# A change to a kernel

A Trainium2 kernel in raw Bass. Each change is traced through the code before it is run; then its result is given, and at the end why.

## The inputs

From the reference program:

~~~python
kernel_name = 'mk_xattn_ffn_d4_seqx_r4_4601e8'
~~~

The reference program's inputs, by name, type and shape:

~~~text
x: float32 [8, 512, 256]
ctx_1024: float32 [8, 512, 256]
mask_BxS2_if0: int32 [8, 512]
mask_Bx1x1xS2_bf1: bool [8, 1, 1, 512]
L0_xattn_Wk: float32 [256, 256]
L0_xattn_bk: float32 [256]
L0_xattn_Wv: float32 [256, 256]
L0_xattn_bv: float32 [256]
L0_xattn_Wq: float32 [256, 256]
L0_xattn_bq: float32 [256]
L0_xattn_Woff: float32 [80, 256]
L0_xattn_boff: float32 [80]
L0_xattn_Wo: float32 [256, 256]
L0_xattn_bo: float32 [256]
L0_ffn_router_w: float32 [256, 14]
L0_ffn_w1: float32 [14, 256, 512]
L0_ffn_b1: float32 [14, 512]
L0_ffn_w2: float32 [14, 512, 256]
L0_ffn_b2: float32 [14, 256]
L1_xattn_Wq: float32 [256, 256]
L1_xattn_bq: float32 [256]
L1_xattn_Wk: float32 [256, 256]
L1_xattn_bk: float32 [256]
L1_xattn_Wv: float32 [256, 256]
L1_xattn_bv: float32 [256]
L1_xattn_Wo: float32 [256, 256]
L1_xattn_bo: float32 [256]
L1_ffn_w1: float32 [1024, 256]
L1_ffn_b1: float32 [1024]
L1_ffn_w2: float32 [256, 1024]
L1_ffn_b2: float32 [256]
L2_xattn_W_Q: float32 [256, 1024]
L2_xattn_W_K: float32 [256, 1024]
L2_xattn_W_V: float32 [256, 1024]
L2_xattn_W_O: float32 [1024, 256]
L2_ffn_W_r: float32 [256, 256]
L2_ffn_W_k: float32 [256, 256]
L2_ffn_W_v: float32 [256, 256]
L2_ffn_mu_r: float32 [256]
L2_ffn_mu_k: float32 [256]
L3_xattn_Wq: float32 [256, 256]
L3_xattn_bq: float32 [256]
L3_xattn_Wk: float32 [256, 256]
L3_xattn_bk: float32 [256]
L3_xattn_Wv: float32 [256, 256]
L3_xattn_bv: float32 [256]
L3_xattn_Wo: float32 [256, 256]
L3_xattn_bo: float32 [256]
L3_ffn_g1: float32 [256]
L3_ffn_w_qkv: float32 [256, 768]
L3_ffn_w_o: float32 [256, 256]
L3_ffn_g2: float32 [256]
L3_ffn_w_router: float32 [256, 8]
L3_ffn_w1: float32 [8, 256, 512]
L3_ffn_w2: float32 [8, 512, 256]
~~~

## The kernel

This version passes the check below. Parts that the changes do not touch are left out, as marked.

~~~python
from contextlib import ExitStack
import concourse.bass as bass
from concourse import mybir
F32 = mybir.dt.float32
BF16 = mybir.dt.bfloat16
I32 = mybir.dt.int32
U32 = mybir.dt.uint32
ACT = mybir.ActivationFunctionType
ALU = mybir.AluOpType
AX_X = mybir.AxisListType.X
P = 128
B, S, D = 8, 512, 256
QT = S // P
TILES = B * QT
DK = D // P
# ... lines 16 to 32 left out
        self.nT = sb("normed_T", [P, DK, B * S])
# ... lines 34 to 49 left out
def batch_cols(b):
    return bass.ds(b * S, S)
# ... lines 52 to 73 left out
def norm_stage(nc, C, keep=None, gain=None, layer=True, src=None):
    src = C.x if src is None else src
    uid = C.n
    with ExitStack() as ctx:
# ... lines 78 to 85 left out
        turned = [ctx.enter_context(nc.psum_tensor(f"turned{i}_{uid}", [P, S], F32)) for i in range(2 * DK)]
# ... lines 87 to 89 left out
        with nc.Block() as block:
# ... lines 91 to 156 left out
            def _(act):
                for n in range(norms):
                    rms = gain is not None and n == norms - 1
                    act.wait_ge(var_ready, n + 1)
                    nc.scalar.activation(std[:], sq[:], ACT.Sqrt, bias=C.eps[:, int(rms):int(rms) + 1]).then_inc(std_ready, 1)
# ... lines 162 to 176 left out
def wide_attention_stage(nc, C, w):
    uid = C.n
    HD, HG = 64, 2
    G = H // HG
    U = HG * QT
    with ExitStack() as ctx:
# ... lines 183 to 187 left out
        w_g = {m: sb(f"w_{m}_group", [P, DK, P]) for m in "qk"}
# ... lines 189 to 197 left out
        ps_p, ps_s, ps_t = psum("ps_proj", 2), psum("ps_scores", 2), psum("ps_turned", 2)
# ... lines 199 to 206 left out
        def steps(eng, project, first, second, group, output, vector=False):
            project(0, 0, 0)
            for s in range(2):
                first(0, 0, 0, s)
            def units(b, g, u, following):
                for s in range(U):
                    if s == U - 2 and following is not None and not vector:
                        project(*following, 1 - u)
                    if vector:
                        second(b, g, u, s)
                    if s < U - 2:
                        first(b, g, u, s + 2)
                    elif following is not None:
                        first(*following, 1 - u, s + 2 - U)
                    if not vector:
                        second(b, g, u, s)
                if vector and following is not None:
                    project(*following, 1 - u)
                group(b, g, u)
            def batch(b, last):
                with eng.Fori(0, G // 2 - 1) as pair:
                    for u in range(2):
                        units(b, pair * 2 + u, u, (b, pair * 2 + (u + 1)))
                units(b, G - 2, 0, (b, G - 1))
                units(b, G - 1, 1, None if last else (b + 1, 0))
                output(b)
            with eng.Fori(0, B - 1) as b:
                batch(b, False)
            batch(B - 1, True)
        none = lambda *a: None
        with nc.Block() as block:
# ... lines 238 to 243 left out
            def _(pool):
                pool.wait_ge(weights, 64)
                with pool.Fori(0, B) as b:
                    pool.wait_ge(v_projected, b * G)
                    nc.gpsimd.tensor_copy(kv_chunk[:], C.ctxT[:, :, batch_cols(b)]).then_inc(kv_staged, 1)
# ... lines 249 to 253 left out
            def _(pe):
                pe.wait_ge(weights, 64)
                def project(b, g, u):
                    n = b * G + g
                    pe.wait_ge(w_staged, (n + 1) * 2)
                    pe.wait_ge(qk_ready, n)
                    if not isinstance(b, int) or b:
                        pe.wait_ge(out_taken, (b - 1 if isinstance(g, int) and g == 0 else b) * QT)
                    pe.wait_ge(kv_staged, b + 1)
                    for i in range(DK):
                        nc.tensor.matmul(ps_p[0][:], w_g["q"][:, i, :], C.nT[:, i, batch_cols(b)], start=(i == 0),
                                         stop=(i == DK - 1))
                    for i in range(DK):
                        ins = nc.tensor.matmul(ps_p[1][:], w_g["k"][:, i, :], kv_chunk[:, i, :], start=(i == 0),
                                               stop=(i == DK - 1))
                    ins.then_inc(projected, 1)
                    pe.wait_ge(v_ready, n)
                    for t in range(QT):
                        for i in range(DK):
                            ins = nc.tensor.matmul(ps_v[:, t * P:(t + 1) * P], kv_chunk[:, i, t * P:(t + 1) * P],
                                                   w_all["v"][:, i, bass.ds(g * P, P)], start=(i == 0), stop=(i == DK - 1))
                    ins.then_inc(v_projected, 1)
# ... lines 276 to 302 left out
                def output(b):
                    pe.wait_ge(heads_copied, (b + 1) * G)
                    pe.wait_ge(qk_ready, (b + 1) * G + (0 if isinstance(b, int) else 1))
                    for t in range(QT):
                        pe.wait_ge(out_taken, b * QT + max(t - 1, 0))
                        for c in range(G):
                            ins = nc.tensor.matmul(ps_p[t % 2][:, :D], headsT[:, c, t * P:(t + 1) * P], wo[:, c, :],
                                                   start=(c == 0), stop=(c == G - 1))
                        ins.then_inc(out_ready, 1)
                steps(pe, project, first, second, group, output)
            @block.scalar
            def _(act):
                def project(b, g, u):
                    act.wait_ge(projected, b * G + g + 1)
                    nc.scalar.activation(q[u][:], ps_p[0][:], ACT.Copy, scale=float(HD) ** -0.5)
                    nc.scalar.activation(k[u][:], ps_p[1][:], ACT.Copy)
                    act.drain().then_inc(qk_ready, 1)
# ... lines 320 to 324 left out
                def second(b, g, u, s):
# ... lines 326 to 329 left out
                    nc.scalar.activation(probsT[h][:, :, t * P:(t + 1) * P],
                                         ps_t[s % 2][:].rearrange("p (c q) -> p c q", c=QT), ACT.Copy).then_inc(copied, 1)
                def group(b, g, u):
                    n = b * G + g
                    act.wait_ge(summed, n + 1)
                    nc.scalar.activation(headsT[:, bass.ds(g, 1), :].rearrange("p g t -> p (g t)") if not isinstance(g, int)
                                         else headsT[:, g, :], ps_o[:], ACT.Copy).then_inc(heads_copied, 1)
                steps(act, project, first, second, group, none)
            @block.vector
            def _(dve):
                def project(b, g, u):
                    dve.wait_ge(v_projected, b * G + g + 1)
                    nc.vector.tensor_copy(v[u][:], ps_v[:].rearrange("p (t c) -> p t c", t=QT)).then_inc(v_ready, 1)
# ... lines 343 to 355 left out
                def output(b):
                    for t in range(QT):
                        dve.wait_ge(out_ready, b * QT + t + 1)
                        x_tile = C.x[:, b * QT + t, :]
                        nc.vector.tensor_tensor(x_tile, x_tile, ps_p[t % 2][:, :D], ALU.add).then_inc(out_taken, 1)
# ... lines 361 to 368 left out
def channel_mix_stage(nc, C, w):
    with ExitStack() as ctx:
        sb, psum = stage_tensors(nc, ctx, C.n)
        wr, wk, wv = (sb(n, [P, DK, D]) for n in ("w_r", "w_k", "w_v"))
        mu, rest = sb("mu", [P, 2, DK]), sb("one_less_mu", [P, 2, DK])
# ... lines 374 to 380 left out
        with nc.Block() as block:
            @block.sync
            def _(sp):
                for to, of in ((wr, w["r"]), (wk, w["k"]), (wv, w["v"])):
                    sp.dma_start(to[:], of.rearrange("(c p) n -> p c n", p=P)).then_inc(weights, 16)
                sp.dma_start(mu[:], w["mu"]).then_inc(weights, 16)
            @block.vector
            def _(dve):
# ... lines 389 to 392 left out
                with dve.Fori(0, B // 2) as pair:
                    for u in range(2):
# ... lines 395 to 406 left out
                        for c in range(DK):
                            dve.wait_ge(k_ready, b * DK + c + 1)
                            bank = ps_k[u * DK + c]
# ... lines 410 to 456 left out
def router_stage(nc, C, w, experts, share, capacity=None, add=None):
    E, N = experts, TILES * experts
    BITS = 30
    with ExitStack() as ctx:
# ... lines 461 to 474 left out
            before, zeros = sb("before", [P, E, TILES]), sb("zeros", [P, TILES])
# ... lines 476 to 478 left out
        turned, taken, less_max, exp_ready = C.sem("turned"), C.sem("taken"), C.sem("less_max"), C.sem("exp_ready")
# ... lines 480 to 487 left out
        with nc.Block() as block:
            @block.sync
            def _(sp):
                for to, of in loads:
                    sp.dma_start(to[:], of).then_inc(weights, 16)
# ... lines 493 to 496 left out
            def _(act):
                act.wait_ge(zeroed, 1)
                with act.Fori(0, B // 2) as pair:
                    for u in range(2):
                        b = pair * 2 + u
                        act.wait_ge(logitsT_ready, b + 1)
                        nc.scalar.activation(logitsT[:E, u, :], ps_l[u][:E, :], ACT.Copy).then_inc(logitsT_copied, 1)
# ... lines 504 to 506 left out
            def _(pe):
                pe.wait_ge(weights, 16 * len(loads))
                with pe.Fori(0, B // 2) as pair:
                    for u in range(2):
# ... lines 511 to 517 left out
                        pe.wait_ge(taken, pair * 2)
# ... lines 519 to 531 left out
            def _(dve):
                dve.wait_ge(weights, 16 * len(loads))
                with dve.Fori(0, B // 2) as pair:
                    for u in range(2):
                        b = pair * 2 + u
                        dve.wait_ge(turned, b + 1)
                        nc.vector.tensor_copy(logits[:, bass.ds(b * QT, QT), :],
                                              ps_t[u][:].rearrange("p (t e) -> p t e", t=QT)[:, :, :E]).then_inc(taken, 1)
# ... lines 540 to 621 left out
def quantised_stage(nc, C, w):
    F = 1024
    FK = F // P
    with ExitStack() as ctx:
# ... lines 626 to 662 left out
        def bias(dve, b, scale, inv, tmp):
# ... lines 664 to 671 left out
        with nc.Block() as block:
# ... lines 673 to 685 left out
            def _(dve):
# ... lines 687 to 703 left out
                nc.vector.tensor_reduce(top[:], C.nT[:].rearrange("p c t -> p (c t)"), AX_X, ALU.max).then_inc(top_ready, 1)
# ... lines 705 to 763 left out
            def _(act):
                act.wait_ge(w_turned, 1)
                nc.scalar.activation(w1T[:, 0, :], ps_w[0][:], ACT.Copy).then_inc(w_copied, 1)
                act.wait_ge(w_turned, 2)
                nc.scalar.activation(w1T[:, 1, :], ps_w[0][:], ACT.Copy).then_inc(w_copied, 1)
                for i in range(2):
                    act.wait_ge(w_turned, 3 + i)
                    nc.scalar.activation(w2T[:, 4 * i:4 * i + 4, :].rearrange("p c d -> p (c d)"), ps_w[0][:],
                                         ACT.Copy).then_inc(w_copied, 1)
                act.wait_ge(n_scaled, 1)
                for c in range(DK):
                    with act.Fori(0, B // 2) as pair:
                        for u in range(2):
                            b = pair * 2 + u
                            act.wait_ge(n_ready, pair * 2 + c * B)
                            nc.scalar.activation(relu_n[:, u, :], C.nT[:, c, batch_cols(b)], ACT.Relu,
                                                 scale=r_in[:, 0:1]).then_inc(relu_ready, 1)
                act.wait_ge(scales_ready, 1)
                with act.Fori(0, B) as b:
                    for f in range(FK):
# ... lines 784 to 788 left out
                        nc.scalar.activation(relu_h[:, f % 2, :], ps_h[f % 4][:], ACT.Relu, scale=q_scale[:, f:f + 1],
                                             bias=q_bias[:, f:f + 1]).then_inc(relu2_ready, 1)
            @block.tensor
            def _(pe):
# ... lines 793 to 808 left out
                def hidden(b, f, ready):
# ... lines 810 to 812 left out
                    ins.then_inc(ready, 1)
# ... lines 814 to 844 left out
def deformable_stage(nc, C, w):
    HD, ROWS = D // H, S + 1
    N = H * NK
    HALF = H // 2
    NH = HALF * NK
    PAIR = 4 * HD
    with ExitStack() as ctx:
# ... lines 852 to 855 left out
        bkv, bq, bo = sb("b_kv", [P, 2 * D]), sb("b_q", [P, D]), sb("b_o", [P, D])
# ... lines 857 to 900 left out
        with nc.Block() as block:
            @block.sync
            def _(sp):
                for to, of in loads:
                    sp.dma_start(to[:], of).then_inc(loaded, 16)
# ... lines 906 to 910 left out
                with sp.Fori(0, B // 2) as pair:
                    for u in range(2):
                        b = pair * 2 + u
                        sp.wait_ge(kv_taken, (b + 1) * QT)
                        for t in range(QT):
                            for ahead in range(2):
                                sp.dma_start(table_of(u, ahead)[t * P:(t + 1) * P],
# ... lines 918 to 943 left out
            def _(act):
                act.wait_ge(loaded, 16 * len(loads))
                def prepare(b):
                    act.wait_ge(q_ready, b * QT)
                    act.wait_ge(kv_ready, b * QT)
                    nc.scalar.activation(kv_chunk[:], C.ctxT[:, :, batch_cols(b)], ACT.Copy)
                    nc.scalar.activation(n_chunk[:], C.nT[:, :, batch_cols(b)], ACT.Copy)
                    act.drain().then_inc(staged, 1)
                    for c in range(DK):
                        act.wait_ge(qT_ready, b * DK + c + 1)
                        nc.scalar.activation(qT[:, c, :], ps_qT[c][:], ACT.Identity, bias=bq_col[:, c:c + 1]) \
                            .then_inc(qT_taken, 1)
                def batch(b, more):
                    for half in range(2 * QT):
                        act.wait_ge(shifted, b * (2 * QT) + half + 1)
                        nc.scalar.activation(score[:], score[:], ACT.Exp).then_inc(exp_ready, 1)
                        if more and half == QT - 1:
# ... lines 961 to 966 left out
            def _(pe):
# ... lines 968 to 971 left out
                def headsT_before(b):
                    return 0 if isinstance(b, int) and b == 0 else (b - 1) * DK
# ... lines 974 to 1004 left out
                def output(b):
                    for c in range(DK):
                        pe.wait_ge(sampled, b + 1)
                        for t in range(QT):
                            ins = nc.tensor.transpose(ps_qT[c][:, t * P:(t + 1) * P], heads[:, t, c * P:(c + 1) * P],
                                                      C.ident[:])
                        ins.then_inc(headsT_turned, 1)
                    for t in range(QT):
                        pe.wait_ge(headsT_copied, (b + 1) * DK)
                        pe.wait_ge(out_taken, b * QT + t)
                        for c in range(DK):
                            ins = nc.tensor.matmul(ps_o[0][:, :D], headsT[:, c, t * P:(t + 1) * P], wo[:, c, :],
                                                   start=(c == 0), stop=(c == DK - 1))
                        ins.then_inc(out_ready, 1)
                prepare(0)
                with pe.Fori(0, B - 1) as b:
                    prepare(b + 1)
                    output(b)
                output(B - 1)
            @block.vector
            def _(dve):
# ... lines 1026 to 1037 left out
                def prepare(b, u, n):
                    now = bass.ds(b, 1)
                    dve.wait_ge(table_written[u], n * (32 * QT))
                    for t in range(QT):
# ... lines 1042 to 1044 left out
                        nc.vector.tensor_tensor(q[u][:, t, :], ps_q[t % 2][:, :D], bq[:], ALU.add).then_inc(q_taken, 1)
# ... lines 1046 to 1056 left out
                    nc.vector.tensor_scalar(whole[:], pos[:], inv_length[:, now], ROUND, ALU.mult, ALU.add)
                    dve.drain()
                    nc.vector.tensor_scalar(whole[:], whole[:], -ROUND, neg_length[:, now], ALU.add, ALU.mult)
# ... lines 1060 to 1062 left out
                    nc.vector.tensor_scalar(over[:], pos[:], 0.0, length[:, now], ALU.is_lt, ALU.mult)
# ... lines 1064 to 1072 left out
                    nc.vector.tensor_tensor(whole[:], whole[:], over[:], ALU.subtract)
                    dve.drain()
                    nc.vector.tensor_tensor(pos[:], pos[:], whole[:], ALU.subtract)
# ... lines 1076 to 1081 left out
                def batch(b, u, n, more):
                    for t in range(QT):
                        tile = b * QT + t
                        for half in range(2):
# ... lines 1086 to 1088 left out
                            by = lambda m: m[u][:, t, own].unsqueeze(2).broadcast_to([P, NH, 2 * HD])
                            nc.vector.tensor_tensor(lo[:], pairs[:, :, :2 * HD], by(w_lo), ALU.mult)
                            nc.vector.tensor_tensor(hi[:], pairs[:, :, 2 * HD:], by(w_hi), ALU.mult)
# ... lines 1092 to 1105 left out
                            nc.vector.tensor_tensor(score[:], score[:], per_head, ALU.subtract)
# ... lines 1107 to 1121 left out
                        if t + 2 < QT or more:
                            nc.vector.tensor_copy(index_tile[t % 2][:], index[:, (t + 2) % QT, :]).then_inc(index_ready, 1)
                        if t == 1 and more:
# ... lines 1125 to 1146 left out
def stacked_attention_stage(nc, C, w, cross=True, causal=False, rope=False, biased=False, masked=False, res=None):
    res = C.x if res is None else res
    uid = C.n
    HD = D // H
    HH, HQ = H // DK, H // DK // 2
    U = HQ * QT
    BLOCKS = {"q": ((0, 0, 3, True), (3, 1, 2, True), (5, 2, 1, True)),
              "k": ((0, 0, 3, False), (3, 0, 2, False), (5, 0, 1, False))}
    MAX_PARTS = 2
    MAX_ROW = 6 * HD + int(masked)
    ROWS = MAX_ROW + MAX_PARTS
    VW = SLOT
    scale = float(HD) ** -0.5
    kvT = C.ctxT if cross else C.nT
    USES0, USES1 = (3, 2) if rope else (2, 1)
    STACKS = 6 + int(masked)
    with ExitStack() as ctx:
        sb, psum = stage_tensors(nc, ctx, uid)
        names = ["q", "k", "v"] + (["q_swap", "k_swap"] if rope else [])
        W = {m: sb(f"w_{m}", [P, DK, D]) for m in names}
        wo = sb("w_o", [P, DK, D])
        kv_chunk = sb("kv_chunk", [P, DK, S])
        full = {m: sb(f"{m}_full", [P, S]) for m in "qk"}
        rest = sb("rest", [P, S])
        parts = {m: sb(f"{m}_parts", [P, 3, S], BF16) for m in "qk"}
        stack = {m: [sb(f"{m}_stack{c}", [P, HH, S], BF16) for c in range(DK)] for m in "qk"}
        v = [sb(f"v{c}", [P, QT, HH, VW]) for c in range(DK)]
        parts_dram = {m: [nc.dram_tensor(f"{m}_parts_dram{c}_{uid}", [3, HD, HH, S], BF16, kind="Internal").ap()
                          for c in range(DK)] for m in "qk"}
# ... lines 1176 to 1182 left out
        if rope:
            cos, sin = sb("cos", [P, S]), sb("sin", [P, S])
            turn = sb("turn", [P, S])
        if biased:
            bq, bk = sb("b_q", [P, DK]), sb("b_k", [P, DK])
# ... lines 1188 to 1194 left out
        ps_p, ps_s, ps_t = psum("ps_proj", 2), psum("ps_scores", 2), psum("ps_scores_T", 2)
# ... lines 1196 to 1198 left out
        q_projected, k_projected, v_projected = C.sem("q_projected"), C.sem("k_projected"), C.sem("v_projected")
        taken0, taken1, v_ready = C.sem("bank0_taken"), C.sem("bank1_taken"), C.sem("v_ready")
        full_ready, q_split, k_split = C.sem("full_ready"), C.sem("q_split"), C.sem("k_split")
        written = [C.sem(f"parts_written{c}") for c in range(DK)]
# ... lines 1203 to 1205 left out
        scored_T, exp_done, roped = C.sem("scored_T"), C.sem("exp_done"), C.sem("roped")
# ... lines 1207 to 1211 left out
        if rope:
            loads += [(cos, w["cos"]), (sin, w["sin"])]
        if biased:
            loads += [(bq, w["bq"]), (bk, w["bk"]),
# ... lines 1216 to 1221 left out
            return (t + 1) * P if causal else S
        def first_query(t):
            return t * P if causal else 0
        def turns(b, g):
# ... lines 1226 to 1248 stand in the diff
            batch(B - 1, True)
        with nc.Block() as block:
            @block.sync
            def _(sp):
                for to, of in loads:
                    sp.dma_start(to[:], of).then_inc(weights, 16)
# ... lines 1255 to 1273 stand in the diff
                    sp.wait_ge(written[c], writes)
                    for m in "qk":
                        for row, part, n, over in BLOCKS[m]:
                            rows = stack[m][c][row * HD:(row + n) * HD, own, :]
                            of = parts_dram[m][c][part:part + n if not over else part + 1, :, own, :] \
                                .rearrange("i d h t -> i d (h t)")
                            if over:
                                of = of.broadcast_to([n, HD, HQ * S])
                            sp.dma_start(rows, of).then_inc(stacked[g], 16)
# ... lines 1283 to 1289 stand in the diff
                    if ahead is not None:
                        quads = sp.snap(ahead[0] * 4 + ahead[1] + 1)
                    if now is None:
                        stack_quad(0, ahead[1], 96)
                        stack_quad(0, ahead[1] + 2, 96)
                    elif not (isinstance(now[0], int) and now[0] == B - 1):
                        sp.wait_ge(scored_T, done)
                        stack_quad(now[0] + 1, now[1], writes)
                    if ahead is not None:
                        c, x = ahead[1] // 2, ahead[1] % 2
                        sp.wait_ge(max_split, quads)
                        for i in range(MAX_PARTS):
                            sp.dma_start(stack["q"][c][MAX_ROW + i:MAX_ROW + i + 1, x * HQ:(x + 1) * HQ, :],
                                         max_parts[x][:, i, :]).then_inc(max_stacked[x], 16)
                none = lambda *a: None
                steps(sp, project, none, quad, none)
# ... lines 1306 to 1326 stand in the diff
                pe.wait_ge(prepared, 1)
                pe.wait_ge(cleared, 10)
                pe.sem_inc(summed, 1)
                def matmuls(bank, m, c, rhs, done):
                    for i in range(DK):
                        ins = nc.tensor.matmul(bank[:], W[m][:, i, c * P:(c + 1) * P], rhs(i), start=(i == 0),
# ... lines 1333 to 1354 stand in the diff
                    for t in range(QT):
                        for i in range(DK):
                            ins = nc.tensor.matmul(ps_p[0][:, t * P:(t + 1) * P], kv_chunk[:, i, t * P:(t + 1) * P],
                                                   W["v"][:, i, c * P:(c + 1) * P], start=(i == 0), stop=(i == DK - 1))
                    ins.then_inc(v_projected, 1)
# ... lines 1360 to 1395 left out
                def turn_outputs(b, g):
                    m = b * 4 + g
                    pe.wait_ge(copied, m + 1)
                    pe.wait_ge(max_split, turns(b, g))
                    pe.wait_ge(normalised, m)
# ... lines 1401 to 1407 stand in the diff
                        if ahead is not None:
# ... lines 1409 to 1414 stand in the diff
                        m = ahead[0] * 4 + ahead[1]
                        pe.wait_ge(maxed, (m + 1) * U + 1)
                        if now is not None:
                            pe.wait_ge(normalised, now[0] * 4 + now[1])
                        pe.wait_ge(max_split, m)
                        nc.tensor.transpose(ps_m[:, :P], neg_max[ahead[1] % 2][:], C.ident[:]).then_inc(max_turned, 1)
                    if now is not None:
                        sums(*now, QT - 1)
                def output(b, at0, at1):
                    taken = (taken0, taken1)
                    turn_outputs(b, 3)
                    for c in range(DK):
                        pe.wait_ge(taken[c], (at0, at1)[c])
                        pe.wait_ge(normalised, (b + 1) * 4)
                        for t in range(QT):
                            ins = nc.tensor.transpose(ps_p[c][:, t * P:(t + 1) * P], heads[:, t, c * P:(c + 1) * P],
                                                      C.ident[:])
                        ins.then_inc(turned, 1)
                    for t in range(QT):
                        pe.wait_ge(headsT_ready, b + 1)
                        pe.wait_ge(taken[t % 2], (at0, at1)[t % 2] + 1 + t // 2)
                        for c in range(DK):
                            ins = nc.tensor.matmul(ps_p[t % 2][:, :D], headsT[:, c, t * P:(t + 1) * P], wo[:, c, :],
                                                   start=(c == 0), stop=(c == DK - 1))
                        ins.then_inc(out_ready, 1)
                none = lambda *a: None
                steps(pe, project, values, quad, output)
            @block.scalar
# ... lines 1443 to 1470 stand in the diff
                    m = b * 4 + g
                    for u in range(U):
                        i, h = u // HQ, u % HQ
                        act.wait_ge(scored_T, m * U + u + 1)
                        if h == 0:
                            act.wait_ge(summed, m * QT + i)
                        q0 = first_query(i)
# ... lines 1478 to 1483 stand in the diff
                        act.wait_ge(turned, b * DK + c + 1)
                        nc.scalar.activation(headsT[:, c, :], ps_p[c][:], ACT.Copy).then_inc((taken0, taken1)[c], 1)
                    act.drain().then_inc(headsT_ready, 1)
                none = lambda *a: None
                steps(act, project, none, quad, output)
            @block.vector
            def _(dve):
                dve.wait_ge(weights, 16 * len(loads))
                if masked:
                    nc.vector.tensor_scalar(mask[:], mask_in[:], 1.0, -NEG, ALU.subtract, ALU.mult)
                if biased:
                    nc.vector.tensor_scalar(bq[:], bq[:], scale, None, ALU.mult)
# ... lines 1496 to 1499 left out
                for c in range(DK):
                    for m in "qk":
                        nc.vector.memset(stack[m][c][6 * HD:6 * HD + 4], 1.0).then_inc(cleared, 1)
                    nc.vector.memset(v[c][:, :, :, HD + 1:], 0.0).then_inc(cleared, 1)
                    nc.vector.memset(v[c][:, :, :, HD:HD + 1], 1.0).then_inc(cleared, 1)
# ... lines 1505 to 1523 stand in the diff
                    if biased:
                        by = bv[:, c * P:(c + 1) * P].rearrange("p (h d) -> p h d", h=HH).unsqueeze(1) \
                            .broadcast_to([P, QT, HH, HD])
                        nc.vector.tensor_tensor(v[c][:, :, :, :HD], of, by, ALU.add).then_inc(v_ready, 1)
                    else:
                        nc.vector.tensor_copy(v[c][:, :, :, :HD], of).then_inc(v_ready, 1)
                    dve.drain().then_inc(taken0, 1)
                def normalise(b, g):
                    dve.wait_ge(outs_turned, b * 4 + g + 1)
                    of = ps_m[:].rearrange("p (t h w) -> p t h w", h=HQ, t=QT)
                    nc.vector.reciprocal(recip[:], of[:, :, :, HD])
                    dve.drain()
# ... lines 1536 to 1542 stand in the diff
                        b, g = ahead
                        m, x = b * 4 + g, g % 2
                        for h in range(HQ):
                            for t in range(QT):
# ... lines 1547 to 1552 stand in the diff
                        dve.wait_ge(max_stacked[x], (b * DK + g // 2) * (16 * MAX_PARTS))
                        nc.vector.tensor_copy(max_parts[x][:, 0, :], ps_m[:U, :P])
                        dve.drain()
                        nc.vector.tensor_tensor(max_parts[x][:, 1, :], ps_m[:U, :P], max_parts[x][:, 0, :], ALU.subtract)
                        dve.drain().then_inc(max_split, 1)
                def output(b, at0, at1):
                    normalise(b, 3)
                    for t in range(QT):
                        dve.wait_ge(out_ready, b * QT + t + 1)
                        x_tile = res[:, b * QT + t, :]
                        taken = (taken0, taken1)[t % 2]
                        if biased:
                            nc.vector.tensor_tensor(added[:], ps_p[t % 2][:, :D], bo[:], ALU.add).then_inc(taken, 1)
                            dve.drain()
                            nc.vector.tensor_tensor(x_tile, x_tile, added[:], ALU.add)
                            dve.drain()
                        else:
                            nc.vector.tensor_tensor(x_tile, x_tile, ps_p[t % 2][:, :D], ALU.add).then_inc(taken, 1)
                steps(dve, project, values, quad, output)
    C.end_stage()
def sparse_experts_stage(nc, C, weights, experts, share, func, R, SLOTS, picks, lower, b2=None):
# ... lines 1574 to 1578 left out
    WIDTH = W1 + W2 + (FK if b2 is not None else 0)
    with ExitStack() as ctx:
# ... lines 1581 to 1599 left out
        b2_e = [sb(f"b2_{u}", [P, D]) for u in range(2)] if b2 is not None else None
# ... lines 1601 to 1616 left out
        PER_W = 16 * (2 if b2 is not None else 1)
# ... lines 1618 to 1620 left out
        with nc.Block() as block:
# ... lines 1622 to 1643 left out
            def _(pool):
# ... lines 1645 to 1665 left out
                def fetch(s, u):
# ... lines 1667 to 1671 left out
                    if b2 is not None:
# ... lines 1673 to 1695 left out
            def _(pe):
                pe.wait_ge(loaded, 16)
                pe.wait_ge(marked, 1)
                of = marks[:].rearrange("p e t -> p (e t)")
                nc.tensor.matmul(ps_h[0][:, :N], below[:], of, start=True, stop=True)
                nc.tensor.matmul(ps_h[1][:, :N], C.ones[:], of, start=True, stop=True).then_inc(counted, 1)
# ... lines 1702 to 1713 left out
                def turn(s, u, n):
# ... lines 1715 to 1720 left out
                def slot(s, u, n, more):
# ... lines 1722 to 1729 left out
                    if more:
                        turn(s + 1, 1 - u, n + u)
# ... lines 1732 to 1738 left out
                turn(0, 0, 0)
# ... lines 1740 to 1745 left out
            def _(act):
                with act.Fori(0, B // 2) as pair:
                    for u in range(2):
                        b = pair * 2 + u
                        act.wait_ge(scattered[u], pair * (16 * QT * picks))
                        for t in range(QT):
                            act.wait_ge(turned, b * QT + t + 1)
                            nc.scalar.activation(rows[u][:, t, :], ps_x[t % 2][:, :D], ACT.Copy).then_inc(copied, 1)
                def copy_in(s, u):
                    act.wait_ge(in_turned, s + 1)
                    for c in range(DK):
                        nc.scalar.activation(slot_T[u][:, c, :], ps_x[c][:, :R_ROWS], ACT.Copy).then_inc(in_copied, 1)
                def slot(s, u, n, more):
                    act.wait_ge(w_got[u], (n + 1) * PER_W)
                    act.wait_ge(out_ready, n * (2 * R))
                    for f in range(FK):
                        act.wait_ge(hid_ready, s * FK + f + 1)
                        nc.scalar.activation(hidden[u][:, f, :], ps_h[f][:, :R_ROWS], func,
                                             bias=w_e[u][:, W1 + W2 + f:W1 + W2 + f + 1] if b2 is not None else 0.0) \
                            .then_inc(hid_acted, 1)
                    if more:
# ... lines 1767 to 1774 left out
            def _(dve):
# ... lines 1776 to 1840 left out
                with dve.Fori(0, B // 2) as pair:
                    for u in range(2):
                        b = pair * 2 + u
                        dve.wait_ge(turned, pair * (2 * QT))
                        nc.vector.tensor_copy(chunk[u][:], C.nT[:, :, batch_cols(b)]).then_inc(chunk_ready, 1)
# ... lines 1846 to 1873 left out
def build(nc, d, stages=None):
    with ExitStack() as ctx:
        C = Core(nc, ctx, d)
# ... lines 1877 to 1904 left out
        steps = {
# ... lines 1906 to 1978 left out
~~~

## The check

Each version is built for the chip and then run in the instruction-level simulator with its race detector on. The run must end, and the outputs must be finite and agree with the reference within bounds. A version can fail by a data race, a semaphore race, a deadlock, NaN or inf, wrong values, a read of memory that it has not written, or a refusal by the build. The simulator fills memory that was never written with NaN and refuses most reads of bytes that still belong to an earlier tile.

## Change 1, to the kernel above

~~~diff
--- before.py
+++ after.py
@@ -1226,23 +1226,25 @@
             return min(b * 4 + g + 3, B * 4) if isinstance(b, int) else b * 4 + g + 3
         def steps(eng, project, values, quad, output):
             for c in range(DK):
-                project(0, c, USES0 * c, USES1 * c)
+                for m in "qk":
+                    project(0, c, USES0 * c, USES1 * c, m)
                 values(0, c, USES0 * c)
-            quad(None, (0, 0))
-            quad(None, (0, 1))
+            quad(None, (0, 0), {})
+            quad(None, (0, 1), {})
             def batch(b, last):
                 more = 0 if last else 1
                 per0, per1 = DK * USES0 + 3, DK * USES1 + 3
                 at0, at1 = DK * USES0 + b * per0, DK * USES1 + b * per1
-                for c in range(DK):
-                    if more:
-                        project(b + 1, c, at0 + c * USES0, at1 + c * USES1)
-                    for x in range(2):
-                        g = 2 * c + x
-                        ahead = (b, g + 2) if g < 2 else ((b + 1, g - 2) if more else None)
-                        quad((b, g), ahead)
-                    if more:
-                        values(b + 1, c, at0 + c * USES0)
+                for g in range(4):
+                    c = g // 2
+                    uses0, uses1 = at0 + c * USES0, at1 + c * USES1
+                    if not more:
+                        beside = {}
+                    elif g % 2 == 0:
+                        beside = {3: lambda: project(b + 1, c, uses0, uses1, "q"), 7: lambda: project(b + 1, c, uses0, uses1, "k")}
+                    else:
+                        beside = {3: lambda: values(b + 1, c, uses0)}
+                    quad((b, g), (b, g + 2) if g < 2 else ((b + 1, g - 2) if more else None), beside)
                 output(b, at0 + more * DK * USES0, at1 + more * DK * USES1)
             with eng.Fori(0, B - 1) as b:
                 batch(b, False)
@@ -1255,19 +1257,15 @@
                 sp.wait_ge(cleared, 10)
                 if masked:
                     sp.wait_ge(prepared, 1)
-                def project(b, c, at0, at1):
+                def project(b, c, at0, at1, m):
                     before = sp.to_reg(b * (16 * STACKS))
                     halves = sp.to_reg(b * DK + c + 1)
-                    sp.wait_ge(q_split, halves)
-                    if not (isinstance(b, int) and b == 0):
+                    sp.wait_ge(q_split if m == "q" else k_split, halves)
+                    if m == "q" and not (isinstance(b, int) and b == 0):
                         sp.wait_ge(stacked[2 * c], before)
                         sp.wait_ge(stacked[2 * c + 1], before)
-                    for m in "qk":
-                        if m == "k":
-                            sp.wait_ge(k_split, halves)
-                        for i in range(3):
-                            sp.dma_start(parts_dram[m][c][i].rearrange("d h t -> h d t"), parts[m][:, i, :]) \
-                                .then_inc(written[c], 16)
+                    for i in range(3):
+                        sp.dma_start(parts_dram[m][c][i].rearrange("d h t -> h d t"), parts[m][:, i, :]).then_inc(written[c], 16)
                 def stack_quad(b, g, writes):
                     c, x = g // 2, g % 2
                     own = slice(x * HQ, (x + 1) * HQ)
@@ -1283,7 +1281,9 @@
                     if masked:
                         sp.dma_start(stack["k"][c][6 * HD:6 * HD + 1, own, :],
                                      mask[:, batch_cols(b)].unsqueeze(1).broadcast_to([1, HQ, S])).then_inc(stacked[g], 16)
-                def quad(now, ahead):
+                def quad(now, ahead, beside):
+                    for work in beside.values():
+                        work()
                     if now is not None:
                         done = sp.snap((now[0] * 4 + now[1] + 1) * U)
                         writes = sp.snap((now[0] + 2) * 96)
@@ -1306,21 +1306,23 @@
             @block.gpsimd
             def _(pool):
                 pool.wait_ge(weights, 16 * len(loads))
-                def project(b, c, at0, at1):
-                    if c == 0:
+                def project(b, c, at0, at1, m):
+                    if c == 0 and m == "q":
                         pool.wait_ge(v_projected, b * DK)
                         nc.gpsimd.tensor_copy(kv_chunk[:], kvT[:, :, batch_cols(b)]).then_inc(kv_staged, 1)
                     n = b * DK + c
-                    for m, split in (("q", q_split), ("k", k_split)):
-                        pool.wait_ge(full_ready, 2 * n + (1 if m == "q" else 2))
-                        nc.gpsimd.tensor_tensor(rest[:], full[m][:], parts[m][:, 0, :], ALU.subtract)
-                        pool.drain()
-                        nc.gpsimd.tensor_copy(parts[m][:, 1, :], rest[:])
-                        pool.drain()
-                        nc.gpsimd.tensor_tensor(parts[m][:, 2, :], rest[:], parts[m][:, 1, :], ALU.subtract)
-                        pool.drain().then_inc(split, 1)
+                    pool.wait_ge(full_ready, 2 * n + (1 if m == "q" else 2))
+                    nc.gpsimd.tensor_tensor(rest[:], full[m][:], parts[m][:, 0, :], ALU.subtract)
+                    pool.drain()
+                    nc.gpsimd.tensor_copy(parts[m][:, 1, :], rest[:])
+                    pool.drain()
+                    nc.gpsimd.tensor_tensor(parts[m][:, 2, :], rest[:], parts[m][:, 1, :], ALU.subtract)
+                    pool.drain().then_inc(q_split if m == "q" else k_split, 1)
+                def quad(now, ahead, beside):
+                    for work in beside.values():
+                        work()
                 none = lambda *a: None
-                steps(pool, project, none, none, none)
+                steps(pool, project, none, quad, none)
             @block.tensor
             def _(pe):
                 pe.wait_ge(weights, 16 * len(loads))
@@ -1333,22 +1335,19 @@
                                                stop=(i == DK - 1))
                     if done is not None:
                         ins.then_inc(done, 1)
-                def project(b, c, at0, at1):
-                    of_n = lambda i: C.nT[:, i, batch_cols(b)]
-                    of_kv = lambda i: kvT[:, i, batch_cols(b)]
-                    pe.wait_ge(taken0, at0)
+                def project(b, c, at0, at1, m):
+                    cols = C.nT if m == "q" else kvT
+                    of = lambda i: cols[:, i, batch_cols(b)]
+                    ready = q_projected if m == "q" else k_projected
+                    use = int(m == "k")
                     if rope:
-                        pe.wait_ge(taken1, at1)
-                        matmuls(ps_p[0], "q", c, of_n, None)
-                        matmuls(ps_p[1], "q_swap", c, of_n, q_projected)
-                        pe.wait_ge(taken0, at0 + 1)
-                        pe.wait_ge(taken1, at1 + 1)
-                        matmuls(ps_p[0], "k", c, of_kv, None)
-                        matmuls(ps_p[1], "k_swap", c, of_kv, k_projected)
+                        pe.wait_ge(taken0, at0 + use)
+                        pe.wait_ge(taken1, at1 + use)
+                        matmuls(ps_p[0], m, c, of, None)
+                        matmuls(ps_p[1], m + "_swap", c, of, ready)
                     else:
-                        matmuls(ps_p[0], "q", c, of_n, q_projected)
-                        pe.wait_ge(taken1, at1)
-                        matmuls(ps_p[1], "k", c, of_kv, k_projected)
+                        pe.wait_ge(*((taken1, at1) if use else (taken0, at0)))
+                        matmuls(ps_p[use], m, c, of, ready)
                 def values(b, c, at0):
                     pe.wait_ge(taken0, at0 + USES0 - 1)
                     pe.wait_ge(kv_staged, b + 1)
@@ -1401,7 +1400,7 @@
                     for t in range(QT):
                         ins = nc.tensor.transpose(ps_m[:, t * P:(t + 1) * P], outs[:, t * P:(t + 1) * P], C.ident[:])
                     ins.then_inc(outs_turned, 1)
-                def quad(now, ahead):
+                def quad(now, ahead, beside):
                     for u in range(U):
                         if now is not None:
                             scores_T(*now, u)
@@ -1409,6 +1408,8 @@
                             scores(*ahead, u)
                         if now is not None and u == HQ - 1 and now[1]:
                             turn_outputs(now[0], now[1] - 1)
+                        if u in beside:
+                            beside[u]()
                         if now is not None and u % HQ == 1 and u > HQ:
                             sums(*now, u // HQ - 1)
                     if ahead is not None:
@@ -1443,28 +1444,27 @@
             def _(act):
                 act.wait_ge(prepared, 1)
                 act.sem_inc(exp_done, 1)
-                def project(b, c, at0, at1):
+                def project(b, c, at0, at1, m):
                     n = b * DK + c
-                    for i, (m, ready, by, bank, taken) in enumerate((("q", q_projected, scale, 0, taken0),
-                                                                     ("k", k_projected, 1.0, 1, taken1))):
-                        split = q_split if m == "q" else k_split
-                        act.wait_ge(split, n)
-                        if c or not (isinstance(b, int) and b == 0):
-                            act.wait_ge(written[1 - c], (b + c) * 96)
-                        if rope:
-                            act.wait_ge(roped, 2 * n + i + 1)
-                            nc.scalar.activation(parts[m][:, 0, :], full[m][:], ACT.Copy).then_inc(full_ready, 1)
-                        else:
-                            act.wait_ge(ready, n + 1)
-                            args = dict(scale=by, bias=(bq if m == "q" else bk)[:, c:c + 1] if biased else 0.0)
-                            nc.scalar.activation(full[m][:], ps_p[bank][:], ACT.Identity, **args)
-                            nc.scalar.activation(parts[m][:, 0, :], ps_p[bank][:], ACT.Identity, **args).then_inc(taken, 1)
-                            act.drain().then_inc(full_ready, 1)
+                    i = int(m == "k")
+                    act.wait_ge(k_split if i else q_split, n)
+                    if c or not (isinstance(b, int) and b == 0):
+                        act.wait_ge(written[1 - c], (b + c) * 96)
+                    if rope:
+                        act.wait_ge(roped, 2 * n + i + 1)
+                        nc.scalar.activation(parts[m][:, 0, :], full[m][:], ACT.Copy).then_inc(full_ready, 1)
+                    else:
+                        act.wait_ge(k_projected if i else q_projected, n + 1)
+                        args = dict(scale=1.0 if i else scale, bias=(bk if i else bq)[:, c:c + 1] if biased else 0.0)
+                        nc.scalar.activation(full[m][:], ps_p[i][:], ACT.Identity, **args)
+                        nc.scalar.activation(parts[m][:, 0, :], ps_p[i][:], ACT.Identity, **args) \
+                            .then_inc(taken1 if i else taken0, 1)
+                        act.drain().then_inc(full_ready, 1)
                 def copy_outputs(b, g):
                     act.wait_ge(summed, (b * 4 + g + 1) * QT + 1)
                     act.wait_ge(outs_turned, b * 4 + g)
                     nc.scalar.activation(outs[:], ps_o[:], ACT.Copy).then_inc(copied, 1)
-                def quad(now, ahead):
+                def quad(now, ahead, beside):
                     if now is None:
                         return
                     b, g = now
@@ -1478,6 +1478,8 @@
                         nc.scalar.activation(exps[i % 2][:, h, q0:], ps_t[u % 2][:, q0:], ACT.Exp).then_inc(exp_done, 1)
                         if u == HQ - 1 and g:
                             copy_outputs(b, g - 1)
+                        if u in beside:
+                            beside[u]()
                 def output(b, at0, at1):
                     copy_outputs(b, 3)
                     for c in range(DK):
@@ -1505,19 +1507,19 @@
                     nc.vector.memset(neg_max[c][:], 0.0).then_inc(cleared, 1)
                 dve.drain()
                 dve.sem_inc(maxed, 1)
-                def project(b, c, at0, at1):
+                def project(b, c, at0, at1, m):
                     if rope:
                         n = b * DK + c
-                        for i, (m, ready, by) in enumerate((("q", q_projected, scale), ("k", k_projected, 1.0))):
-                            dve.wait_ge(ready, n + 1)
-                            dve.wait_ge(q_split if m == "q" else k_split, n)
-                            nc.vector.scalar_tensor_tensor(out=full[m][:], in0=ps_p[0][:], scalar=by, in1=cos[:],
-                                                           op0=ALU.mult, op1=ALU.mult).then_inc(taken0, 1)
-                            nc.vector.scalar_tensor_tensor(out=turn[:], in0=ps_p[1][:], scalar=by, in1=sin[:],
-                                                           op0=ALU.mult, op1=ALU.mult).then_inc(taken1, 1)
-                            dve.drain()
-                            nc.vector.tensor_tensor(full[m][:], full[m][:], turn[:], ALU.add).then_inc(roped, 1)
-                            dve.drain()
+                        dve.wait_ge(q_projected if m == "q" else k_projected, n + 1)
+                        dve.wait_ge(q_split if m == "q" else k_split, n)
+                        by = scale if m == "q" else 1.0
+                        nc.vector.scalar_tensor_tensor(out=full[m][:], in0=ps_p[0][:], scalar=by, in1=cos[:],
+                                                       op0=ALU.mult, op1=ALU.mult).then_inc(taken0, 1)
+                        nc.vector.scalar_tensor_tensor(out=turn[:], in0=ps_p[1][:], scalar=by, in1=sin[:],
+                                                       op0=ALU.mult, op1=ALU.mult).then_inc(taken1, 1)
+                        dve.drain()
+                        nc.vector.tensor_tensor(full[m][:], full[m][:], turn[:], ALU.add).then_inc(roped, 1)
+                        dve.drain()
                 def values(b, c, at0):
                     dve.wait_ge(v_projected, b * DK + c + 1)
                     of = ps_p[0][:].rearrange("p (t h d) -> p t h d", t=QT, h=HH)
@@ -1536,7 +1538,7 @@
                     to = heads[:, :, g * HQ * HD:(g + 1) * HQ * HD].rearrange("p t (h d) -> p t h d", h=HQ)
                     nc.vector.tensor_tensor(to, of[:, :, :, :HD], recip[:].unsqueeze(3).broadcast_to([P, QT, HQ, HD]),
                                             ALU.mult).then_inc(normalised, 1)
-                def quad(now, ahead):
+                def quad(now, ahead, beside):
                     if now is not None and now[1] and ahead is None:
                         normalise(now[0], now[1] - 1)
                     if ahead is not None:
@@ -1547,6 +1549,8 @@
                                 dve.wait_ge(scored, m * U + h * QT + t + 1)
                                 nc.vector.tensor_reduce(neg_max[x][:, h * QT + t:h * QT + t + 1],
                                                         ps_s[t % 2][:, :keys(t)], AX_X, ALU.max, negate=True).then_inc(maxed, 1)
+                                if h * QT + t in beside:
+                                    beside[h * QT + t]()
                             if h == 1 and now is not None and now[1]:
                                 normalise(now[0], now[1] - 1)
                         dve.wait_ge(max_turned, m + 1)
~~~

### Trace

1. Diff, in order.
 - `steps`: `project` is called per `m` in "qk"; `quad` takes `beside`, a map from `u` to work. Even `g` places project q at u=3 and k at u=7; odd `g` places `values(b + 1, c, uses0)` at u=3. Before, `values` ran after `quad` 2c+1.
 - SP: `project` split by `m`; `quad` runs the work first. `parts_dram`, `written`, `stacked`, `q_split`, `k_split`.
 - Pool: same split; `kv_chunk`, `rest`, `parts`.
 - PE: `project` split, banks `ps_p[0]`, `ps_p[1]`, `taken0`, `taken1`; `beside` after `turn_outputs`, before `sums`.
 - ACT: split; `beside` after `copy_outputs`.
 - DVE: rope part split; `beside` after the reduce at `h * QT + t`; `values` writes `v[c]`.

2. Sizes. The row count `6 * HD + 3` must fit in 128 partitions. D is 256 and HD=16 fits, so H=16, HH=8, HQ=4 and U=16. Slots 3 and 7 exist on PE, ACT and DVE. DVE runs `beside` only under `if ahead is not None`. When `more` is 1, `ahead` is `(b, g + 2)` or `(b + 1, g - 2)`, never None; when `more` is 0, `beside` is `{}`. ACT returns early only for `now is None`, which is passed `{}`. The lambdas capture `c`, `uses0` and `uses1`, but they are called inside the same trip. Nothing is dropped.

3. Does SP stall in a cycle? In quad (b,0), SP first waits for `q_split` and `k_split` of (b+1,0). These need PE u=3 and u=7 of quad (b,0). PE there needs the stacks and max rows of (b,0), sent by SP in the prologue or in quad (b-1,2), and the stacks of (b,2), sent in the prologue or in quad (b-1,2). All are earlier on SP. `stacked[2 * c]` at (b+1)·16·STACKS counts `stack_quad` for batches 0..b, also earlier. No cycle appears.

4. ACT and Pool. ACT for (b+1,0) waits for `written[1]` at (b+1)·96, which SP issued for batch b. For (b+1,1) it waits for `written[0]` at (b+2)·96, issued by SP at the head of quad (b,0). Each `parts[m]` is thus free before it is overwritten. Without rope, `full[m]` is guarded by `act.wait_ge(k_split if i else q_split, n)`. Pool rewrites `kv_chunk` after `v_projected` reaches (b+1)·2, that is, after both `values` of batch b. These are in order.

5. PSUM banks. Without rope, USES0=2. For b=0, at0 = 4: the prologue gives `taken0` two per c, from ACT's q and DVE's v drain, so 4. Project q waits for 4, then ACT makes it 5 at u=3. PE `values` waits for `at0 + USES0 - 1` = 5 one quad later. For c=1 the base is 6, met once DVE drains the v of c=0. Bank 1 for k waits for `taken1` at 2, then 3. With rope, q waits for at0 and k for at0+1 on both banks, `values` for at0+2. Each bank is used in the same sequence as before.

6. Do `turn_outputs` and `beside` at u=3 lock each other? PE turns (b,g-1) before the work; ACT runs `copy_outputs(b, g - 1)` before its own. `copy_outputs` needs the sums of g-1, finished at the tail of the earlier PE quad. `max_split` for `turns(b,0)` = 4b+3 comes from DVE quad (b,0), and for `turns(b,1)` = 4b+4 from quad (b,1). `normalised` ≥ 4b+2 for turning (b,2) is produced at h=1 of DVE quad (b,2). Everything needed was issued earlier on its queue, so the run proceeds.

7. Who still reads `v[c]` when `values` writes it? The allocation is `v = [sb(f"v{c}", [P, QT, HH, VW]) for c in range(DK)]`: one copy per c, shared by all batches. Take b=0, g=1, c=0.
 - PE, u=3: `beside[3]` runs `values(1, 0, ...)`, waits for `taken0` and `kv_staged` at 2, multiplies batch 1's values into `ps_p[0]`, increments `v_projected` to 3.
 - DVE, after the reduce for ahead (0,3) slot 3: `dve.wait_ge(v_projected, b * DK + c + 1)` = 3 passes, and `nc.vector.tensor_copy(v[c][:, :, :, :HD], of)` (or the biased add) overwrites all 8 heads of `v[0]`.
 - PE, u=5: `sums(0, 1, 0)`; u=9: `sums(0,1,1)`; u=13: `sums(0,1,2)`; after the loop `sums(*now, QT - 1)`. These form the outputs of batch 0, quad 1, from `v[0]`.
 In the version before, `values(b+1, c)` stood after both quads, so PE's in-order matmuls had finished every sum before `v_projected` rose. That was the only guard that covered every sum before `v[c]` was overwritten; the printed DVE `values` has no wait on `summed`, and none was added.

8. Is there an order between the copy and the sum at u=5? The body of `sums` is left out, but it is called with the `now` quad, and batch 0's `v_ready` count was already reached in the prologue. A higher hidden count would not fit the calls before the change. Could `maxed` order the pair? PE's `scores` for ahead at u=5 reuses the bank of u=3, so it needs that reduce, which DVE issues before `beside[3]`. The reduce at u=4, issued after the copy, is needed only for u=6 (its wait line is left out; two score banks alternate). So the first sum and DVE's write to `v[0]` have no semaphore between them in either direction: a read by TensorE and a write by VectorE on the same SBUF bytes. The Trainium skill's overview says that engines run in parallel and synchronise only through semaphores, and that unsynchronised access to the same memory is a hazard.

9. What of the later sums? By u=9 PE has waited for later `maxed` increments, issued by DVE after the copy and its drain, so those sums would read batch 1's values while weighting with batch 0's probabilities. That would also be numerically wrong, but only at the end of the run. The same happens for g=3 with `v[1]`, and in each of the B-1 loop trips. The sums of quad 2c are safe, since they precede `values` on PE.

10. Weighing. Operands, banks and signatures keep their legality, and no waiting cycle was found. The fault is the early rewrite of the single-buffered `v[c]`. The race detector should meet it first, in batch 0, quad 1, between DVE's copy into `v[0]` and PE's sum at u=5; wrong values would rank behind it. The forecast is a data race.

Verdict before the run: it fails with a data race (chance of passing: 4 in 100).

### Result

The version failed with a data race.

~~~text
RaceCondition: Single-core race (core 0)
WRITE(v0_90) without proper synchronization with prior op READ(v0_90) which is PE instruction #1395, but this WRITE is only synchronized with PE instructions through #1390.
Prior Instruction I-5735 :  PE Matmult wait:S[exp_done_117]>=R[PE_tmp_5724] out=[dt.float32@ps_out0_90_set:[[512, 32], [1, 512]]] in=[dt.float32@exps0_90_set:[[2048, 128], [1, 512]], dt.float32@v0_90_set+128:[[1024, 128], [1, 32]]] start_tensor_calc=True stop_tensor_calc=False tile_size=(128, 32) tile_position=(0, 0) 
Current Instruction I-7347 : DVE TensorTensor wait:S[v_projected_97]>=R[DVE_tmp_7344] out=[dt.float32@v0_90_set:[[1024, 128], [32, 32], [1, 16]]] in=[dt.float32@ps_proj0_90_set:[[512, 128], [1, 512]], dt.float32@b_v_90_set:[[256, 128], [0, 4], [1, 128]]] op=AluOpType.add  update:S[v_ready_100]++1
~~~

## Trying a fix

Steps 7 and 8 found it: the READ, I-5735 at `v0_90_set+128`, is head 4, so quad 1's sum; the WRITE, I-7347, is `values`' biased add. `v_projected` must rise after quad 2c+1's last sum; waiting on `summed` at DVE slot 3 would deadlock through `maxed`. Only `values` moves.

~~~diff
--- before.py
+++ after.py
@@ -1244,6 +1244,8 @@
                         beside = {3: lambda: project(b + 1, c, uses0, uses1, "q"), 7: lambda: project(b + 1, c, uses0, uses1, "k")}
                     else:
-                        beside = {3: lambda: values(b + 1, c, uses0)}
+                        beside = {}
                     quad((b, g), (b, g + 2) if g < 2 else ((b + 1, g - 2) if more else None), beside)
+                    if more and g % 2:
+                        values(b + 1, c, uses0)
                 output(b, at0 + more * DK * USES0, at1 + more * DK * USES1)
             with eng.Fori(0, B - 1) as b:
~~~

PE's queue puts every sum over `v[c]` before the value matmuls, and `v_projected` carries that to DVE, for both c. Bank 0 still goes q, v without rope and q, k, v with it, so the `taken0` counts hold. The q and k projections stay inside the even quads. The remaining risk is a fault in that interleaving that the first race hid, in a left-out wait or another stage variant; the traced counts make it unlikely. Chance of passing: 91 in 100.

The patched version passed the check.

The pass confirms that the race is gone; the patched version was not run on a chip. The patch cures the fault and gives up the value projection inside odd quads. "`v_projected` must rise after quad 2c+1's last sum" is too strong: DVE's copy could instead follow its quad's `max_turned` wait with a wait on `summed`. The deadlock "through `maxed`" can be seen in printed lines: PE does `pe.wait_ge(maxed, (m + 1) * U + 1)` before `sums(*now, QT - 1)`, and DVE's reduces of slots 4 to 15 would stand behind the wait at slot 3. The other placement was not run, and it rests on the left-out waits and increment of `sums`.

## Why change 1 failed

Writing the new contents of a single buffer needs an order after the last read of the old ones. The rule comes from the code's semaphores and the Trainium skill's overview: engines are ordered only by semaphores, and unsynchronised access is a real hazard. Before the change, the value matmuls stood behind the last sum in PE's in-order queue, and `v_projected` carried that order to DVE. Change 1 issues them before the sums of quad 2c+1, so `v_projected` no longer covers those reads. A chip could therefore multiply batch b's probabilities by batch b+1's values (not run).

The trace in hindsight. The forecast was right, by the right cause, and step 7 decided it. The message bears out HD=16 and HH=8 from step 2.

Step 3 is false in "the stacks and max rows of (b,0), sent by SP in the prologue or in quad (b-1,2)": `stack_quad(now[0] + 1, now[1], writes)` sends those stacks in quad (b-1,0); only the max rows go in (b-1,2). Its conclusion stands. Step 5 is loose in "on both banks": with rope, bank 1 waits for `taken1` at at1 and at1+1, not at0 and at0+1; its conclusion stands too.

Steps 8 and 9 rest on left-out `scores` and `sums` lines. The result settles the missing order for the reported sum; the wrong values of step 9 remain not run, and the patched version lacks that fault.

To carry over. When the production of a single-buffered tile is moved earlier among its consumer's steps, check that the overwrite still waits, through the same semaphore or another, for the last read of the old contents. Where only issue position gave that guard, list every later read in the same trip.
